# A change to a kernel

A Trainium2 kernel in Tile. Each change is traced through the code before it is run; then its result is given, and at the end why.

## The inputs

From the reference program:

~~~python
kernel_name = 'mk_conv_preact_d2_conv_nchw64_e1c7c7'
def setup_inputs(seed: int = 0):
    np.random.seed(seed)
    _w = jnp.asarray
    def _rec_inputs():
        import jax
        import jax.numpy as jnp
        _gk = jax.random.key(seed)
        x = -0.0006537 + 1.001 * jax.random.normal(jax.random.fold_in(_gk, 1), (4, 64, 96, 96), jnp.float32)
        return x
    x = _rec_inputs()
    def _L0_conv_setup():
        import jax, jax.numpy as jnp
        import numpy as np
        key = jax.random.key(seed)
        ks = jax.random.split(key, 10)
        B, C, H, W = (4, 64, 96, 96)
        C8 = C // 8
        R = C // 16
        s = 0.05
        return {'x': jax.random.normal(ks[0], (B, C, H, W), dtype=jnp.float32), 'wq': jax.random.normal(ks[1], (C8, C), dtype=jnp.float32) * s, 'bq': jnp.zeros((C8,), dtype=jnp.float32), 'wk': jax.random.normal(ks[2], (C8, C), dtype=jnp.float32) * s, 'bk': jnp.zeros((C8,), dtype=jnp.float32), 'wv': jax.random.normal(ks[3], (C, C), dtype=jnp.float32) * s, 'bv': jnp.zeros((C,), dtype=jnp.float32), 'ca_w1': jax.random.normal(ks[4], (R, C), dtype=jnp.float32) * s, 'ca_w2': jax.random.normal(ks[5], (C, R), dtype=jnp.float32) * s}
    _L0_conv_all = _L0_conv_setup()
    _L0_conv_in = {k: v for k, v in _L0_conv_all.items() if k in ('wq', 'bq', 'wk', 'bk', 'wv', 'bv', 'ca_w1', 'ca_w2', )}
    del _L0_conv_all
    def _L1_conv_setup():
        import jax, jax.numpy as jnp
        import numpy as np
        key = jax.random.key(seed)
        ks = jax.random.split(key, 5)
        B, C_in, C_out, H, W, k = (16, 64, 64, 256, 256, 16)
        scale = 1.0 / (C_in * C_out)
        return {'u': jax.random.normal(ks[0], (B, C_in, H, W), dtype=jnp.float32), 'W_pos_re': scale * jax.random.normal(ks[1], (C_in, C_out, k, k), dtype=jnp.float32), 'W_pos_im': scale * jax.random.normal(ks[2], (C_in, C_out, k, k), dtype=jnp.float32), 'W_neg_re': scale * jax.random.normal(ks[3], (C_in, C_out, k, k), dtype=jnp.float32), 'W_neg_im': scale * jax.random.normal(ks[4], (C_in, C_out, k, k), dtype=jnp.float32)}
    _L1_conv_all = _L1_conv_setup()
    _L1_conv_in = {k: v for k, v in _L1_conv_all.items() if k in ('W_pos_re', 'W_pos_im', 'W_neg_re', 'W_neg_im', )}
    del _L1_conv_all
    return {
        "x": x,
        "L0_conv_wq": _L0_conv_in["wq"],
        "L0_conv_bq": _L0_conv_in["bq"],
        "L0_conv_wk": _L0_conv_in["wk"],
        "L0_conv_bk": _L0_conv_in["bk"],
        "L0_conv_wv": _L0_conv_in["wv"],
        "L0_conv_bv": _L0_conv_in["bv"],
        "L0_conv_ca_w1": _L0_conv_in["ca_w1"],
        "L0_conv_ca_w2": _L0_conv_in["ca_w2"],
        "L1_conv_W_pos_re": _L1_conv_in["W_pos_re"],
        "L1_conv_W_pos_im": _L1_conv_in["W_pos_im"],
        "L1_conv_W_neg_re": _L1_conv_in["W_neg_re"],
        "L1_conv_W_neg_im": _L1_conv_in["W_neg_im"],
    }
~~~

## The kernel

This version passes the check below. Parts that the changes do not touch are left out, as marked.

~~~python
from contextlib import ExitStack
import concourse.bass as bass
import concourse.tile as tile
from concourse import mybir
from concourse._compat import with_exitstack
F32 = mybir.dt.float32
F32R = mybir.dt.float32r
AF = mybir.ActivationFunctionType
ALU = mybir.AluOpType
AX = mybir.AxisListType
PSUM = bass.MemoryType.PSUM
P = 128
B, C, H, W = 4, 64, 96, 96
N = H * W
NPAIR = B // 2
C8 = C // 8
R = C // 16
KW = 16
KH = 32
NB = 512
NBLK = N // NB
NCH = N // P
TILES = 2 * NCH
SIZE, HEAD = 7, 4
DIRECT = 12
AHEAD = 6 * SIZE
ALL = NPAIR * NBLK * TILES
ENGINES = {mybir.EngineType.PE, mybir.EngineType.Activation, mybir.EngineType.DVE}
LAG = 8
SIDE = 4
U = KH * KW * 4
UPAD = 4 * SIDE
STRIP = 8 * W
SQ = 32
NSQ = H // SQ
NSTRIP = N // STRIP
ADDED = (6, 8, 10)
GN_EPS = 1e-5
QK = 4 * C8
FIRST = {"wq": P, "wk": P, "wv": C + 2 * C8, "pav": P, "bq": 1, "bk": 1, "low": 2, "nhalf": 1,
         "bv": P, "bqk": 2 * C8}
SECOND = {"w1": 2 * R, "w2": P, "ident": P, "fw": 2 * KW, "fh": 4 * KH, "gh": 2 * H, "gw": 4 * W}
PLACE, _at = {}, 0
for _name, _n in {**FIRST, **SECOND}.items():
    PLACE[_name] = slice(_at, _at + _n)
    _at += _n
NCONST = _at
NFIRST = sum(FIRST.values())
NSLOT = 6
NLATE = 3 * NSQ * P
@with_exitstack
def tile_kernel(ctx: ExitStack, tc: tile.TileContext, x, cst, late, spec, out):
    nc = tc.nc
    xf = x.rearrange("b c h w -> (b c) (h w)")
    outf = out.rearrange("b c h w -> (b c) (h w)")
    const = ctx.enter_context(tc.tile_pool(name="const", bufs=1))
    xpool = ctx.enter_context(tc.tile_pool(name="xpool", bufs=1))
    small = ctx.enter_context(tc.tile_pool(name="small", bufs=2))
    dram = ctx.enter_context(tc.tile_pool(name="dram", bufs=1, space=bass.MemoryType.DRAM))
    cs = const.tile([P, NCONST], F32, tag="cs", name="cs")
    xs = []
    for p in range(NPAIR):
        xt = xpool.tile([P, N], F32, tag=f"x{p}", name=f"x{p}")
        for s in range(9):
            parts = 2 if p == 0 and s == 8 else 1
            for i in range(parts):
                cols = bass.ts(parts * s + i, N // 9 // parts)
                nc.sync.dma_start(xt[:, cols], xf[bass.ts(p, P), cols])
        if p == 0:
            nc.sync.dma_start(cs[:, :NFIRST], cst[:, :NFIRST])
        xs.append(xt)
    nc.sync.dma_start(cs[:, NFIRST:], cst[:, NFIRST:])
    vT = xpool.tile([P, NCH, P], F32, tag="vT", name="vT")
    def named(name, rows=P):
        return cs[:rows, PLACE[name]]
    pav, nhalf, low_sb, ident = named("pav"), named("nhalf"), named("low"), named("ident")
    turn = [0]
    def evacuate(dst, src):
        turn[0] ^= 1
        if turn[0]:
            nc.vector.tensor_copy(dst, src)
        else:
            nc.scalar.copy(dst, src)
    def group_stats(stats, bank, name):
        mv = small.tile([P, 2], F32, tag=f"mv_{name}", name=f"mv_{name}", bufs=1)
        mr = small.tile([P, 2], F32, tag=f"mr_{name}", name=f"mr_{name}")
        t = small.tile([P, 1], F32, tag="t", name=f"t_{name}")
        def first():
            nc.vector.bn_aggr(mv, stats.rearrange("p s k -> p (s k)"))
        def second():
            pm = bank(f"pm_{name}")
            nc.tensor.matmul(pm[:, 0:1], pav, mv[:, 0:1], start=True, stop=True)
            nc.vector.tensor_copy(mr[:, 0:1], pm[:, 0:1])
            d = small.tile([P, 1], F32, tag="d", name=f"d_{name}")
            nc.vector.tensor_tensor(d, mv[:, 0:1], mr[:, 0:1], ALU.subtract)
            nc.vector.scalar_tensor_tensor(t, d, d, mv[:, 1:2], ALU.mult, ALU.add)
        def third():
            pv = bank(f"pv_{name}")
            last = nc.tensor.matmul(pv[:, 0:1], pav, t, start=True, stop=True)
            ve = small.tile([P, 1], F32, tag="ve", name=f"ve_{name}")
            nc.vector.tensor_scalar(ve, pv[:, 0:1], GN_EPS, None, ALU.add)
            nc.gpsimd.tensor_tensor(mr[:, 1:2], ve, nhalf, ALU.pow)
            return last
        return mr, [first, second, third], mv
    def normalize(dst, src, mr):
        nc.vector.tensor_scalar(dst, src, mr[:, 0:1], mr[:, 1:2], ALU.subtract, ALU.mult)
    class Layer1:
        def __init__(self, p, gate, bank, move, queues):
            self.p, self.gate, self.bank, self.move, self.queues = p, gate, bank, move, queues
            self.vd = dram.tile([KH, 32, KW * C], F32, tag=f"vd{p}", name=f"vd_{p}")
            self.vt = None
        def combine(self, s, old):
            cols = bass.ts(s, STRIP)
            nc.vector.scalar_tensor_tensor(xs[self.p][:, cols], xs[self.p][:, cols], self.gate,
                                           old, ALU.mult, ALU.add)
        def spread(self, mr):
            p = self.p
            self.rs = small.tile([P, 3, 2], F32, tag="rs", name=f"rs_{p}")
            pr = self.bank(f"pr_{p}")
            for b in range(2):
                for part in range(2):
                    self.last = nc.tensor.matmul(pr[bass.ts(part, C), bass.ts(b, 2)],
                                                 ident[:, bass.ts(b, C)], mr,
                                                 start=True, stop=True)
            v = pr[:, :4].rearrange("q (b t) -> q t b", t=2)
            m = small.tile([P, 2], F32, tag="m", name=f"m_{p}")
# ... lines 127 to 130 left out
        def constant_mode(self):
            for part in range(2):
                rows = bass.ts(part, C)
                at = self.ut[rows, 2 * part:2 * part + 2]
                nc.vector.tensor_tensor(at, at, self.rs[rows, 2, :], ALU.add)
        def mix(self, q, half):
            pv = self.bank(f"pv_{self.p}_{q}_{half}")
            for k in range(2):
                kw = half * 2 + k
                for g in range(4):
                    at = ((4 * q + g) * KW + SIDE * kw) * 4
                    self.last = nc.tensor.matmul(
                        pv[bass.ts(g, 32), :].rearrange("q (n k o) -> q n k o", n=SIDE, o=C)[
                            :, :, k, :],
                        self.ut[:, at:at + 32],
                        self.wts[4 * q + g].rearrange("q (n k o) -> q n k o", n=SIDE, o=C)[
                            :, :, kw, :], start=True, stop=True)
            vm = self.vms[q].rearrange("q (n m) -> q n m", n=SIDE)
            self.move(vm[:, :, bass.ts(half, 2 * C)], pv.rearrange("q (n m) -> q n m", n=SIDE))
            if half == 0:
                return
            if q < KH // 4 - 1 and self.p == 1:
                self.queues[q % 2].dma_start(
                    self.vd[4 * q:4 * q + 4].rearrange("h s m -> (h s) m"), self.vms[q])
            else:
                for g in (0, 2, 3, 1):
                    stored = self.queues[min(g, 2)].dma_start(
                        self.vd[4 * q + g, :4 * SIDE], self.vms[q][32 * g:32 * g + 4 * SIDE, :])
            if self.p == 0 and q in (5, 7):
                self.back(q)
            elif q == 7:
                with tc.issue_after(stored.ins):
                    self.back(5)
                self.back(7)
        def back(self, q):
            if self.vt is None:
                self.vt = self.place_of_vt()
            row, M = 32 * KW * C, KW // SIDE * C
            first = KH // 2 * (q == 7)
            for b in range(2):
                for slot in range(2):
                    to = 64 * b + 32 * slot + first
                    of = self.vd[first, 2 * slot + b, :]
                    of = bass.AP(tensor=of.tensor, offset=of.offset,
                                 ap=[[row, 16], [4 * KW * C + M, SIDE], [1, M]])
                    self.queues[1 if q == 5 else 2 * slot].dma_start(
                        self.vt[to:to + 16, :].rearrange("h (n m) -> h n m", n=SIDE), of)
    class Hidden(Layer1):
        def __init__(self, p, gate, bank, move, work):
            super().__init__(p, gate, bank, move, (nc.sync,) * 3)
            self.work = work
            self.stats = small.tile([P, 2 * NSTRIP, 6], F32, tag="stats1", name=f"stats1_{p}")
            self.olds, self.xts, self.ah = {}, {}, None
            self.xd = dram.tile([NSTRIP, P, STRIP], F32, tag=f"xd{p}", name=f"xd_{p}")
            self.ad = dram.tile([H, 2 * KW, P], F32, tag=f"ad{p}", name=f"ad_{p}")
            self.zd = dram.tile([H, 2 * KW, 2, C], F32, tag=f"zd{p}", name=f"zd_{p}")
        def more_room(self):
            room = self.work.tile([P, 2 * KW * P], F32, tag="ah", name=f"room_{self.p}")
            rooms = [room[:, bass.ts(i, KW * C)] for i in range(4)]
            self.wts = (self.wts + rooms[:3]) * (KH // 8)
            self.place_of_vt = lambda: rooms[3]
        def fetch(self, s):
            p = self.p
            self.olds[s] = self.work.tile([P, STRIP], F32, tag="old", bufs=2, name=f"old_{p}_{s}")
            nc.sync.dma_start(self.olds[s], xf[bass.ts(p, P), bass.ts(s, STRIP)])
        def result(self, s, x1d):
            cols, old = bass.ts(s, STRIP), self.olds[s]
            if s + 1 < NSTRIP:
                self.fetch(s + 1)
            self.combine(s, old)
            nc.sync.dma_start(x1d[:, cols], xs[self.p][:, cols])
            nc.vector.transpose(old, xs[self.p][:, cols])
            nc.sync.dma_start(self.xd[s], old)
            for i in (2 * s, 2 * s + 1):
                nc.vector.bn_stats(self.stats[:, i, :], xs[self.p][:, bass.ts(i, STRIP // 2)])
        def turned(self, s):
            self.xts[s] = self.work.tile([W, STRIP // W * P], F32, tag="xT", bufs=2,
                                         name=f"xT_{self.p}_{s}")
            for n in range(NSQ):
                nc.sync.dma_start(
                    self.xts[s][bass.ts(n, SQ), :].rearrange("w (h k c) -> w h k c", k=4, c=SQ),
                    self.xd[s].rearrange("(k w) (h n c) -> n w h k c", k=4, n=NSQ, c=SQ)[n])
        def stats_steps(self):
            mr, steps, _ = group_stats(self.stats, self.bank, f"l1_{self.p}")
            return steps + [lambda: self.spread(mr)]
        def along_w(self, m):
            pa = self.bank(f"pa_{self.p}_{m}")
            for g in range(4):
                nc.tensor.matmul(pa[bass.ts(g, 2 * KW), :], named("fw", W),
                                 self.xts[2 * m + g // 2][:, bass.ts(g % 2, NB)],
                                 start=True, stop=True)
            ae = self.work.tile([P, NB], F32, tag="ae", bufs=2, name=f"ae_{self.p}_{m}")
            self.move(ae, pa)
            if self.ah is None:
                self.ah = self.work.tile([P, 2 * KW * P], F32, tag="ah", name=f"ah_{self.p}")
            for g in range(4):
                nc.sync.dma_start(
                    self.ad[16 * m + 4 * g:16 * m + 4 * g + 4].rearrange("i k c -> k i c"),
                    ae[bass.ts(g, 2 * KW), :].rearrange("k (i c) -> k i c", c=P))
            rows = bass.ts(m, 16)
            nc.sync.dma_start(self.ah[rows, :],
                                     self.ad[rows].rearrange("h k c -> h (k c)"))
        def along_h(self, b):
            ah = self.ah.rearrange("h (s k b c) -> h s k b c", k=KW, b=2, c=C)
            u = self.ut[:, :U].rearrange("q (h k n s b) -> q n k h s b", h=KH, n=SIDE, s=2, b=2)
            if b == 0:
                nc.vector.memset(self.ut[:, U:], 0.0)
            pu = self.bank(f"pu_{self.p}_{b}")
            fh = named("fh", H)
            for s in range(2):
                for part in range(2):
                    first = KH * (2 - s - part)
                    for k in range(2):
                        nc.tensor.matmul(pu[bass.ts(2 * part + k, SQ), :], fh[:, first:first + KH],
                                         ah[:H, s, :, b, bass.ts(k, SQ)],
                                         start=(s == 0), stop=(s == 1))
            t = self.work.tile([P, NB], F32, tag="ae", bufs=2, name=f"t_{self.p}_{b}")
            nc.vector.transpose(t, pu)
            t = t.rearrange("q (n k h) -> q n k h", n=SIDE, h=KH)
            lo, hi = slice(0, C), slice(C, P)
            nc.vector.tensor_scalar(u[:, :, :, :, 0, b], t, self.rs[:, 0, b:b + 1], None, ALU.mult)
# ... lines 252 to 255 left out
        def weights(self, rows):
            for h in rows:
                nc.sync.dma_start(self.wts[h], spec[h])
        def back_h(self, e, half):
            first = e * KW + half * (KW // 2)
            ks = slice(first, first + KW // 2)
            pz = self.banks(2)
            for b in range(2):
                rows = bass.ts(b, 2 * KH)
                nc.tensor.matmul(pz[:H, b, :], named("gh")[rows, bass.ts(e, H)],
                                 self.vt[rows, bass.ts(half, KW // 2 * C)], start=True, stop=True)
            for b in range(2):
                zt = self.work.tile([P, NB], F32, tag="ae", bufs=2, name=f"zt_{self.p}_{b}_{first}")
# ... lines 269 to 271 left out
            for j in range(4):
                nc.sync.dma_start(
                    self.z[32 * j + first:32 * j + first + KW // 2, :, :],
                    self.zd[j::4, ks, :, :].rearrange("h k b o -> k h (b o)"))
        def back_w(self, s, x1d):
            cols = bass.ts(s, STRIP)
            old = self.work.tile([P, STRIP], F32, tag="old", bufs=2, name=f"x1_{self.p}_{s}")
            nc.sync.dma_start(old, x1d[:, cols])
            py = self.banks(2)
            for i in range(2):
                for r in range(2):
                    rows, at = bass.ts(r, C), bass.ts(r, 2 * W)
                    for b in range(2):
                        nc.tensor.matmul(py[bass.ts(b, C), r, bass.ts(i, 2 * W)],
                                         self.z[rows, 2 * s + i, bass.ts(b, C)],
                                         named("gw")[rows, at], start=True, stop=True)
            o = old.rearrange("p (i r m) -> p i r m", i=2, r=2)
            nc.vector.tensor_tensor(
                o, py[:, :, :4 * W].rearrange("p r (i m) -> p i r m", i=2), o, ALU.add)
            nc.sync.dma_start(outf[bass.ts(self.p, P), cols], old)
    with tc.tile_pool(name="work", bufs=1) as work, \
            tc.tile_pool(name="kv", bufs=1) as kvp, \
            tc.tile_pool(name="q", bufs=2) as qp, \
            tc.tile_pool(name="att", bufs=1) as attp, \
            tc.tile_pool(name="ps_s", bufs=1, space=PSUM) as ps_s:
        banks = ps_s.tile([P, 8, NB], F32, tag="banks", name="banks")
        spare = [0]
        at = attp.tile([P, 14, NB], F32, tag="at", name="at")
        kT = kvp.tile([P, NBLK, 2, P], F32R, tag="kT", name="kT")
        split = [dram.tile([NBLK, QK, 3, NB], F32, tag=f"qk{p}", name=f"qk_{p}") for p in range(NPAIR)]
        stage = work.tile([P, 2 * KW * P], F32, tag="ah", name="stage").rearrange(
            "p (s m) -> p s m", m=NB // 2)
        def bank_a(name):
            return banks[:, spare[0], :]
        projected = [None]
        attended = [None]
        mark = [None]
        def low_or_high(dst, u, h, is_low):
            mark[0] = nc.vector.scalar_tensor_tensor(dst, h.bitcast(F32), is_low, u,
                                                     ALU.mult, ALU.add)
        def key_matmuls(p, s, side=0):
            pp = bank_a(f"pk_{p}_{s}")[:, bass.ts(side, NB // 2)]
            for e in range(2):
                cols = bass.ts(e, P // 2)
                projected[0] = nc.tensor.matmul(
                    pp[cols, :], named("wk")[:, cols],
                    xs[p][:, bass.ts(2 * s + e, NB // 2)], start=True, stop=True)
            return pp
        def key_splits(p, s, pp, ahead=False):
            shape = [P, NB // 2]
            u = qp.tile(shape, F32, tag="turned", name=f"full_k_{p}_{s}")
            h = qp.tile(shape, F32R, tag="t", name=f"high_k_{p}_{s}", bufs=1)
            if ahead:
                both(u, h, pp, named("bk"))
            else:
                nc.vector.tensor_scalar(u, pp, named("bk"), None, ALU.add)
                nc.vector.tensor_copy(h, u)
            low_or_high(kT[:, s, :, :], u.rearrange("p (m h) -> p h m", h=2),
                        h.rearrange("p (m h) -> p h m", h=2), low_sb[:, 1:2])
        def both(u, h, pp, bias):
            nc.scalar.activation(u, pp, AF.Identity, bias=bias)
            nc.vector.tensor_copy(h, u)
        def keys(p, s):
            key_splits(p, s, key_matmuls(p, s))
        def values_of(p, s, width=C + 2 * C8):
# ... lines 337 to 347 left out
            def values():
                for b in range(2):
                    nc.vector.tensor_tensor(
                        vT[:, 4 * s:4 * s + 4, bass.ts(b, C)].rearrange(
                            "p (h a) m -> p a h m", h=2),
                        pp[:, b, :, :C].rearrange("p (a h) m -> p a h m", h=2),
                        named("bv")[:, :C].unsqueeze(1).unsqueeze(1).to_broadcast([P, 2, 2, C]),
                        ALU.add)
            if width == C:
                return values
            u = qp.tile([P, 2, 4, 2 * C8], F32, tag="u", name=f"u_{p}_{s}")
# ... lines 359 to 364 left out
            def rest():
                t = qp.tile([P, 3, 2, 2, QK], F32R, tag="t", name=f"t_{p}_{s}", bufs=1)
# ... lines 367 to 376 left out
                turned = qp.tile([P, 3, 2, NB // 8], F32, tag="turned", name=f"turned_{p}_{s}")
# ... lines 378 to 385 left out
        def known_keys(p, s):
            come = stage[:, s % 16, :]
            for r in range(4):
                nc.gpsimd.dma_start(come[bass.ts(r, QK), :],
                                    split[p][s][:, r % 2, bass.ts(r // 2, NB // 2)])
            return lambda: nc.vector.tensor_copy(
                kT[:, s, :, :], come.rearrange("p (m h) -> p h m", h=2))
        def queries(p, n):
            q = qp.tile([P, NB], F32R, tag="q", name=f"q_{p}_{n}")
            for i in range(8):
                nc.sync.dma_start(
                    q[bass.ts(i, QK // 2), :].bitcast(F32),
                    split[p][n][bass.ts(i // 2 % 2, QK // 2), 2, :])
            return q
        def first_queries():
            pq = bank_a("pq_first")
            projected[0] = nc.tensor.matmul(pq, named("wq"), xs[0][:, :NB], start=True, stop=True)
            q = qp.tile([P, NB], F32R, tag="q", name="q_first")
            def splits():
                qu, qh = at[:, 12, :], at[:, 13, :].bitcast(F32R)
                both(qu, qh, pq, named("bq"))
                low_or_high(q, qu, qh, low_sb[:, 0:1])
            return q, splits
        def energies(t):
            for i in range(total[t] - sizes[t], total[t]):
                r = 32 * (i % 4)
                nc.tensor.matmul(banks[:, bank_of(i), :],
                                 kT[r:r + 32, i % TILES // 8, i // 4 % 2, :],
                                 ask[i // TILES][r:r + 32, :], start=True, stop=True)
        def bank_of(i):
            return order[burst[i]][i - total[burst[i]] + sizes[burst[i]]]
        def parts(t):
            head = heads[t]
            for lo, part in ((0, order[t][:head]), (head, order[t][head:])):
                if part:
                    yield 7 * (t % 2) + lo, min(part), len(part)
        def place(i):
            of, bank, _ = next(p for p in parts(burst[i]) if p[1] <= bank_of(i) < p[1] + p[2])
            return of + bank_of(i) - bank
        def sigmoids(t):
            for of, bank, n in parts(t):
                nc.scalar.activation(at[:, of:of + n, :], banks[:, bank:bank + n, :], AF.Sigmoid)
        def values_times(t):
            h = done[t - 1] if t else 0
            while h < done[t]:
                n = 1 if h % 2 or h + 1 == done[t] else 2
                yield h // 2, slice(h % 2 * NB // 2, (h % 2 + n) * NB // 2)
                h += n
# ... lines 434 to 448 left out
        def stats_of(p):
            stats = small.tile([P, NBLK, 6], F32, tag="stats", name=f"stats0_{p}")
            mr, steps, mv = group_stats(stats, bank_a, f"l0_{p}")
            each = [lambda s=s: nc.vector.bn_stats(stats[:, s, :], xs[p][:, bass.ts(s, NB)])
                    for s in range(NBLK)]
            norm = [lambda s=s: normalize(xs[p][:, bass.ts(s, NB)], xs[p][:, bass.ts(s, NB)], mr)
                    for s in range(NBLK)]
            return each + steps, norm, mv
        sums = [small.tile([P, NBLK], F32, tag=f"sums{p}", name=f"sums_{p}") for p in range(2)]
        maxs = [small.tile([P, NBLK], F32, tag=f"maxs{p}", name=f"maxs_{p}") for p in range(2)]
        def after(p):
            f = small.tile([P, 2], F32, tag="f", name=f"f_{p}")
            hid = small.tile([2 * R, 2], F32, tag="hid", name=f"hid_{p}")
            gate = small.tile([P, 1], F32, tag="gate", name=f"gate_{p}")
            def means():
                tot = small.tile([P, 1], F32, tag="tot", name=f"tot_{p}")
                nc.vector.tensor_reduce(tot, sums[p], AX.X, ALU.add)
                nc.vector.tensor_scalar(f[:, 0:1], tot, 1.0 / N, None, ALU.mult)
                nc.vector.tensor_reduce(f[:, 1:2], maxs[p], AX.X, ALU.max)
            def hidden():
                ph = bank_a(f"ph_{p}")
                nc.tensor.matmul(ph[:2 * R, 0:2], named("w1"), f, start=True, stop=True)
                nc.vector.tensor_scalar(hid, ph[:2 * R, 0:2], 0.0, None, ALU.max)
            def gates():
                pg = bank_a(f"pg_{p}")
                projected[0] = nc.tensor.matmul(pg[:, 0:2], named("w2", 2 * R), hid,
                                                start=True, stop=True)
                gsum = small.tile([P, 1], F32, tag="gsum", name=f"gsum_{p}")
                nc.vector.tensor_reduce(gsum, pg[:, 0:2], AX.X, ALU.add)
                nc.scalar.activation(gate, gsum, AF.Sigmoid)
            return gate, [means, hidden, gates], f
        def warm(s, n=NB // 2):
            nc.tensor.matmul(banks[:, 7, :n], xs[0][:, s * NB:s * NB + P], xs[0][:, s * NB:s * NB + n],
                             start=True, stop=True)
        table = small.tile([P, 1], F32, tag="t", name="table")
# ... lines 484 to 514 left out
        def end(t, step):
            ends.setdefault(t, []).append(step)
        def arrive(t, p, s):
            come = []
            end(t, lambda: come.append(known_keys(p, s)))
            end(t + (2 if p == 0 else 6), lambda: come[0]())
        chain, ready, started = [], [0], [0]
        def follow(own, step, wait=1, since=0):
            chain.append((own, step, wait, since))
        early = []
        def fetch():
            held = xpool.tile([P, N], F32, tag="x0", name="w_early")
            early.extend(held[:, bass.ts(i, KW * C)] for i in range(9))
            for i, w in enumerate(early):
                nc.gpsimd.dma_start(w, spec[NSLOT + i])
        def second_layer(first):
            gate, steps, _ = after(0)
            end(first, steps[0])
            for step in steps[1:]:
                follow(True, step, 2)
            l1 = Hidden(0, gate, bank_a, lambda dst, src: nc.vector.tensor_copy(dst, src), work)
            l1.banks = lambda n: banks[:, spare[0]:spare[0] + n, :]
            x1d = dram.tile([P, N], F32, tag="x1", name="x1d")
            end(first + 3, lambda: l1.fetch(0))
            for s in range(NSTRIP):
                end(first + 7 + 6 * s, lambda s=s: l1.result(s, x1d))
                end(first + 9 + 6 * s, lambda s=s: l1.turned(s))
            for m in range(H // 16):
                follow(True, lambda m=m: l1.along_w(m), 1, 22 + 12 * m)
            stats = l1.stats_steps()
            follow(None, stats[0])
            for step in stats[1:]:
                follow(True, step, 2)
            def workspace():
                ws = xpool.tile([P, N], F32, tag="x0", name="ws")
                l1.ut = ws[:, :U + UPAD]
                rows = [ws[:, U + UPAD + KW * C * i:U + UPAD + KW * C * (i + 1)]
                        for i in range(6)]
                l1.wts = rows[:5]
                l1.vms = [rows[5]] * (KH // 4)
                l1.z = ws[:, U + UPAD:U + UPAD + 3072].rearrange("q (h m) -> q h m", m=P)
                l1.weights(range(5))
            def more_room():
                l1.more_room()
                l1.weights(range(5, 8))
                l1.constant_mode()
            def mixing(q, half):
                l1.mix(q, half)
                if half and q + 2 < KH // 4:
                    l1.weights(range(4 * q + 8, 4 * q + 12))
            follow(None, workspace)
            for b in range(2):
                follow(True, lambda b=b: l1.along_h(b), 2)
            follow(None, more_room)
            for q in range(KH // 4):
                for half in range(2):
                    follow(True, lambda q=q, half=half: mixing(q, half), 2)
            for i in range(4):
                follow(2, lambda i=i: l1.back_h(i // 2, i % 2), 4 if i else 7)
            for s in range(NSTRIP):
                follow(2, lambda s=s: l1.back_w(s, x1d), 4 if s else 9)
            follow(None, fetch, 30)
# ... lines 577 to 583 left out
        def bank_order(few, odd, n):
            if way < 0:
                odd = not odd
            if few:
                a = [4, 5, 6, 3, 2, 1]
            elif n == HEAD:
                a = [4, 5, 6, 7, 3, 2, 1] if odd else [3, 4, 5, 6, 2, 1, 0]
            else:
                a = [5, 6, 7, 4, 3, 2, 1] if odd else [4, 5, 6, 3, 2, 1, 0]
                if way > 0 and n:
                    a[4:] = a[:3:-1]
            return a if way > 0 else [7 - bank for bank in a]
# ... lines 596 to 666 left out
        T = len(sizes)
# ... lines 668 to 672 left out
        with tc.manual_schedule(engines=ENGINES):
# ... lines 674 to 678 left out
            for t in range(T):
# ... lines 680 to 689 left out
                at_work = next((i for i in range(old, len(items)) if sum(
                    c.stop - c.start for _, c in items[:i]) >= heads[min(t + 1, T - 1)] * NB // 2), len(items))
                attend(items[old:at_work])
                i, put_by = 0, []
                for size, step in together.get(t, ()):
                    spare[0] = min(order[t + 1][i:i + size])
                    i += size
                    put_by += [step() or (lambda: None)]
                attend(items[at_work:])
                for step in put_by:
# ... lines 700 to 707 left out
        with tc.issue_after(attended[0].ins):
            for n in (NB, NB // 2):
                nc.tensor.matmul(banks[:, 3, :n], cs[:, :P], cs[:, :n], start=True, stop=True)
        for step in steps:
            step()
    with tc.tile_pool(name="tail", bufs=1, reuse_waits="tile") as tail, \
            ExitStack() as banks:
        def psum(name, bufs=1):
            return banks.enter_context(
                tc.tile_pool(name=name, bufs=bufs, space=PSUM, reuse_waits="tile"))
        def place_of(tag, name):
            return tail.tile([P, KW * C], F32, tag=tag, name=name)
        def weight(tag, h):
            wts[h] = place_of(tag, f"w_{h}")
            nc.gpsimd.dma_start(wts[h], spec[h])
        wts = {NSLOT + i: w for i, w in enumerate(early)}
        for h in range(NSLOT - 4):
            weight(f"w{h}", h)
        lc = tail.tile([P, NLATE], F32, tag="late", name="lc")
        nc.gpsimd.dma_start(lc, late)
        fw = lc[:, :NSQ * P]
        fh = lc[:, NSQ * P:3 * NSQ * P].rearrange("q (s m) -> q s m", s=2)
        w_mid = tail.tile([P, 4 * KW * C], F32, tag="z", name="w_mid")
        for i in range(4):
            wts[NSLOT - 4 + i] = w_mid[:, bass.ts(i, KW * C)]
            nc.gpsimd.dma_start(wts[NSLOT - 4 + i], spec[NSLOT - 4 + i])
        def occupy(n, behind, pool):
            pd = pool.tile([P, NB], F32, tag="idle", bufs=1, name=f"idle_{behind.ins.name}")
            with tc.issue_after(behind.ins):
                for _ in range(n):
                    nc.tensor.matmul(pd, cs[:, :P], cs[:, :NB], start=True, stop=True)
        small_bank = psum("ps_m")
        l1 = Layer1(1, gate, lambda name: small_bank.tile([P, NB], F32, tag="m", name=name),
                    evacuate, (nc.sync, nc.gpsimd, nc.scalar))
        l1.wts = wts
        occupy(4, projected[0], small_bank)
        x1 = xs[1]
        mr, steps, mv = group_stats(None, l1.bank, "l1_1")
        nc.vector.scalar_tensor_tensor(mv[:, 0:1], f[:, 0:1], gate, mv1[:, 0:1], ALU.mult, ALU.add)
        less = small.tile([P, 1], F32, tag="less", name="less")
        nc.vector.tensor_scalar(less, mv[:, 0:1], -1.0, None, ALU.mult)
        squares = small.tile([P, NSTRIP], F32, tag="squares", name="squares")
        pa_bank, pu_bank = psum("ps_w"), psum("ps_u")
        pu = [pu_bank.tile([P, NB], F32, tag=f"u{b}", name=f"pu_{b}") for b in range(2)]
        along_h = []
        for s in ADDED:
            cols = bass.ts(s, STRIP)
            nc.scalar.activation(x1[:, cols], x1[:, cols], AF.Copy, scale=gate)
            nc.gpsimd.dma_start(x1[:, cols], again[:, cols], accum_op=ALU.add)
        for s in range(NSTRIP):
            cols = bass.ts(s, STRIP)
            if s not in ADDED:
                l1.combine(s, again[:, cols])
            xt = place_of(f"t{s % 4}", f"xt_{s}")[:, :STRIP]
            nc.vector.transpose(xt, x1[:, cols])
            nc.scalar.activation(again[:, cols], x1[:, cols], AF.Square, bias=less,
                                 accum_out=squares[:, s:s + 1])
            n, i = divmod(s, NSTRIP // NSQ)
            if i == 0:
                pa = pa_bank.tile([P, 2 * NB], F32, tag="a", name=f"pa_{n}", bufs=2)
            v = xt.rearrange("q (h n c) -> q n h c", n=NSQ, c=SQ)
            for k in range(NSQ):
                last = nc.tensor.matmul(pa[:, bass.ts(i, STRIP // NSQ)], fw[:, bass.ts(k, P)],
                                        v[:, k], start=(k == 0), stop=(k == NSQ - 1))
# ... lines 772 to 782 left out
            if n == 0:
                along_h[0](0)
                along_h[0](1)
        with tc.issue_after(last.ins):
            along_h[1](1)
        var = small.tile([P, 1], F32, tag="var", name="var")
        nc.vector.tensor_reduce(var, squares, AX.X, ALU.add)
        nc.vector.tensor_scalar(mv[:, 1:2], var, 1.0 / N, None, ALU.mult)
        steps[1]()
# ... lines 792 to 794 left out
        for i in range(9):
            h = NSLOT + 9 + i
            wts[h] = again[:, bass.ts(i, KW * C)]
            nc.gpsimd.dma_start(wts[h], spec[h])
        late_rows = iter(range(NSLOT + 18, KH))
        for tag in ("t2", "t3", "t1", "a0", "a1", "a2"):
            weight(tag, next(late_rows))
        l1.spread(mr)
        occupy(4, l1.last, small_bank)
        l1.ut = tail.tile([P, U + UPAD], F32, tag="u", name="u_1")
        nc.vector.memset(l1.ut[:, U:], 0.0)
        u = l1.ut[:, :U].rearrange("q (h k n s b) -> q n k h s b", n=SIDE, s=2, b=2, h=KH)
        lo, hi = slice(0, C), slice(C, P)
        t = place_of("s", "t")
        for b in range(2):
            tb = t[:, bass.ts(b, NB)]
            nc.vector.transpose(tb, pu[b].rearrange("q (c k) -> q k c", k=KW))
            tb = tb.rearrange("q (n k h) -> q n k h", n=SIDE, h=KH)
            nc.scalar.activation(u[:, :, :, :, 0, b], tb, AF.Copy, scale=l1.rs[:, 0, b:b + 1])
            nc.vector.tensor_scalar(u[lo, :, :, :, 1, b], tb[hi], l1.rs[hi, 1, b:b + 1], None,
                                    ALU.mult)
            nc.vector.tensor_scalar(u[hi, :, :, :, 1, b], tb[lo], l1.rs[lo, 0, b:b + 1], None,
                                    ALU.mult)
        l1.constant_mode()
        for tag in ("t0", "s"):
            weight(tag, next(late_rows))
        l1.vms = [tail.tile([P, KW * C], F32, tag="vm", bufs=4, name=f"vm_{q}")
                  for q in range(KH // 4)]
        banks.close()
        mix_bank = psum("ps_v", 1)
        l1.bank = lambda name: mix_bank.tile([P, NB], F32, tag="v", name=name, bufs=7)
        l1.place_of_vt = lambda: place_of("w0", "vt")
        gh = tail.tile([P, 2 * P], F32, tag="gh", name="gh_in_fours")
        nc.vector.memset(gh, 0.0)
        for e in range(2):
            nc.vector.tensor_copy(
                gh[:, bass.ts(e, P)].rearrange("q (j i) -> q j i", j=4)[:, :, :H // 4],
                named("gh")[:, bass.ts(e, H)].rearrange("q (i j) -> q j i", j=4))
        for q in range(KH // 4):
            l1.mix(q, 0)
            l1.mix(q, 1)
        occupy(9, l1.last, mix_bank)
        banks.close()
        pz_bank, NO = psum("ps_z"), C // 4
        pz = [[pz_bank.tile([P, NB], F32, tag=f"z{b}{i}", name=f"pz_{b}_{i}") for i in range(4)]
              for b in range(2)]
        for i in range(4):
            for e in range(2):
                for b in range(2):
                    last = nc.tensor.matmul(
                        pz[b][i][:, bass.ts(e, KW * NO)], gh[bass.ts(b, 2 * KH), bass.ts(e, P)],
                        l1.vt[bass.ts(b, 2 * KH), :].rearrange("q (k o) -> q k o", o=C)[
                            :, :, bass.ts(i, NO)], start=True, stop=True)
        z = tail.tile([P, P, SQ], F32, tag="z", name="z_1")
        for i in range(4):
            for b in range(2):
                nc.vector.transpose(z[:, b * C + i * NO:b * C + (i + 1) * NO, :],
                                    pz[b][i].rearrange("q (k o) -> q o k", o=NO))
        banks.close()
        py_bank = psum("ps_y", 3)
        occupy(2, last, py_bank)
        for s in range(NSTRIP):
            py = py_bank.tile([P, 2, NB], F32, tag="y", name=f"py_{s}")
            for i in range(2):
                for r in range(2):
                    rows = bass.ts(r, C)
                    nc.tensor.matmul(py[:, r, bass.ts(i, 2 * W)], z[rows, :, 2 * s + i],
                                     named("gw")[rows, bass.ts(r, 2 * W)], start=True, stop=True)
            cols = bass.ts(s, STRIP)
            o = x1[:, cols].rearrange("q (i r m) -> q i r m", i=2, r=2)
            nc.vector.tensor_tensor(
                o, py[:, :, :4 * W].rearrange("q r (i m) -> q i r m", i=2), o, ALU.add)
            (nc.sync, nc.scalar)[s % 2].dma_start(outf[bass.ts(1, P), cols], x1[:, cols])
def _constants(l0):
    import numpy as np
    kh = np.r_[0:KH // 2, H - KH // 2:H]
    kw = np.arange(KW)
    tw = 2 * np.pi * ((np.arange(W)[:, None] * kw) % W) / W
    th = 2 * np.pi * ((np.arange(H)[:, None] * kh) % H) / H
    cw, sw, ch, sh = np.cos(tw), np.sin(tw), np.cos(th), np.sin(th)
    ortho = 1.0 / np.sqrt(H * W)
    twice = np.where(kw == 0, 1.0, 2.0)[:, None] * ortho
    row = np.arange(P)
    a = np.zeros((P, NCONST), np.float32)
    def put(name, what, rows=slice(0, P)):
        a[rows, PLACE[name]] = what
# ... lines 881 to 885 left out
    for b in range(2):
        rows = slice(b * C, (b + 1) * C)
        at = PLACE["wv"].start
        for i, w in enumerate(("wv", "wq", "wk")):
            n = len(l0[w])
            a[rows, at:at + n] = l0[w].T
            at += n
        for i, w in enumerate(("bq", "bk")):
            at = PLACE["bqk"].start + i * C8
            a[:, at:at + C8] = l0[w][None, :]
        a[rows, PLACE["w1"].start + b * R:PLACE["w1"].start + (b + 1) * R] = l0["ca_w1"].T
        a[b * R:(b + 1) * R, PLACE["w2"].start + b * C:PLACE["w2"].start + (b + 1) * C] = \
            l0["ca_w2"].T
    put("bv", np.tile(l0["bv"], 2)[None, :])
    put("pav", np.kron(np.eye(P // 2), np.full((2, 2), 0.5)))
    put("low", -np.stack([row % 2, row // 16 % 2], 1))
    put("nhalf", -0.5)
    put("ident", np.eye(P))
    put("fw", np.concatenate([cw, -sw], 1) * ortho, slice(0, W))
    put("fh", np.concatenate([-ch, sh, ch, -sh], 1), slice(0, H))
    gh = [np.concatenate([ch.T, -sh.T], 0), np.concatenate([sh.T, ch.T], 0)]
    put("gh", np.tile(np.concatenate(gh, 1), (2, 1)))
    put("gw", np.kron(np.eye(4), np.concatenate([twice * cw.T, -twice * sw.T], 0)))
    fw = np.concatenate([cw, -sw], 1) * ortho
    b = [np.kron(np.eye(4), fw[n * SQ:(n + 1) * SQ]) for n in range(NSQ)]
    for c, s in ((ch, sh), (sh, -ch)):
        for n in range(NSQ):
            rows = slice(n * SQ, (n + 1) * SQ)
            m = np.concatenate([np.kron(np.eye(2), c[rows]), np.kron(np.eye(2), s[rows])], 1)
            b.append(np.tile(m, (2, 1)))
    return a, np.concatenate(b, 1).astype(np.float32)
def kernel(**inputs):
    import numpy as np
    import concourse.bacc as bacc
    from concourse.bass_utils import run_bass_kernel_spmd
    given = {k: np.asarray(a) for k, a in inputs.items()}
    l0 = {k[len("L0_conv_"):]: a for k, a in given.items() if k.startswith("L0_conv_")}
    rows = [np.stack([given[f"L1_conv_W_{s}_re"], given[f"L1_conv_W_{s}_im"]])
            .transpose(3, 0, 1, 4, 2) for s in ("pos", "neg")]
    cst, late = _constants(l0)
    sent = {
        "x": given["x"],
        "cst": cst,
        "late": late,
        "spec": np.concatenate(rows).reshape(KH, P, KW * C),
    }
    nc = bacc.Bacc("TRN2", target_bir_lowering=False, num_devices=1)
    arrays, args = {}, []
    for name, a in sent.items():
        arrays[f"in_{name}_dram"] = np.ascontiguousarray(a)
        args.append(nc.dram_tensor(f"in_{name}_dram", a.shape, mybir.dt.from_np(a.dtype),
                                   kind="ExternalInput").ap())
    args.append(nc.dram_tensor("out_0_dram", (B, C, H, W), F32, kind="ExternalOutput").ap())
    with tile.TileContext(nc) as tc:
        tile_kernel(tc, *args)
    r = run_bass_kernel_spmd(nc, [arrays], core_ids=[0])
    return r.results[0]["out_0_dram"]
~~~

## The check

Each version is built for the chip and then run in the instruction-level simulator with its race detector on. The run must end, and the outputs must be finite and agree with the reference within bounds. A version can fail by a data race, a semaphore race, a deadlock, NaN or inf, wrong values, a read of memory that it has not written, or a refusal by the build. The simulator fills memory that was never written with NaN and refuses most reads of bytes that still belong to an earlier tile. Tile gives a tile its slot at its first write; tiles of one tag take their slots in the order in which the code first writes them, while other ready work may be reordered; a deadlock over slots is found when the kernel is built.

## Change 1, to the kernel above

~~~diff
--- before.py
+++ after.py
@@ -48,6 +48,8 @@
 NFIRST = sum(FIRST.values())
 NSLOT = 6
 NLATE = 3 * NSQ * P
+NPICK = 2
+PICK = P + 4 * (NPICK - 1)
 @with_exitstack
 def tile_kernel(ctx: ExitStack, tc: tile.TileContext, x, cst, late, spec, out):
     nc = tc.nc
@@ -149,32 +151,46 @@
             self.move(vm[:, :, bass.ts(half, 2 * C)], pv.rearrange("q (n m) -> q n m", n=SIDE))
             if half == 0:
                 return
-            if q < KH // 4 - 1 and self.p == 1:
-                self.queues[q % 2].dma_start(
-                    self.vd[4 * q:4 * q + 4].rearrange("h s m -> (h s) m"), self.vms[q])
-            else:
-                for g in (0, 2, 3, 1):
-                    stored = self.queues[min(g, 2)].dma_start(
+            if self.p == 0 or q < KH // 4 - NPICK:
+                for g in range(4):
+                    queue = self.queues[2 if q == KH // 4 - NPICK - 1 and g > 1 else 0]
+                    stored = queue.dma_start(
                         self.vd[4 * q + g, :4 * SIDE], self.vms[q][32 * g:32 * g + 4 * SIDE, :])
             if self.p == 0 and q in (5, 7):
-                self.back(q)
-            elif q == 7:
+                self.back(KH // 2 * (q == 7), KH // 2, self.queues[0])
+            if self.p == 1 and q == 4:
+                self.vt = self.place_of_vt()
+                nc.vector.memset(self.vt, 0.0)
+                self.back(0, KH // 2, self.queues[1])
+            if self.p == 1 and q == KH // 4 - NPICK - 1:
                 with tc.issue_after(stored.ins):
-                    self.back(5)
-                self.back(7)
-        def back(self, q):
+                    self.back(KH // 2, KH // 2 - 4 * NPICK, self.queues[0])
+        def pick(self, picks):
+            last = KH // 4 - 1
+            pd = [self.bank(f"picked_{n}") for n in range(SIDE)]
+            for q in range(last - NPICK + 1, last + 1):
+                for n in range(SIDE):
+                    at = n * PICK + 4 * (last - q)
+                    self.last = nc.tensor.matmul(
+                        pd[n][:, :KW // SIDE * C], picks[:, at:at + P],
+                        self.vms[q][:, bass.ts(n, KW // SIDE * C)],
+                        start=(q == last - NPICK + 1), stop=(q == last))
+            for n in range(SIDE):
+                cols = bass.ts(n, KW // SIDE * C)
+                nc.vector.tensor_tensor(self.vt[:, cols], pd[n][:, :KW // SIDE * C],
+                                        self.vt[:, cols], ALU.add)
+        def back(self, first, rows, queue):
             if self.vt is None:
                 self.vt = self.place_of_vt()
             row, M = 32 * KW * C, KW // SIDE * C
-            first = KH // 2 * (q == 7)
             for b in range(2):
                 for slot in range(2):
                     to = 64 * b + 32 * slot + first
                     of = self.vd[first, 2 * slot + b, :]
                     of = bass.AP(tensor=of.tensor, offset=of.offset,
-                                 ap=[[row, 16], [4 * KW * C + M, SIDE], [1, M]])
-                    self.queues[1 if q == 5 else 2 * slot].dma_start(
-                        self.vt[to:to + 16, :].rearrange("h (n m) -> h n m", n=SIDE), of)
+                                 ap=[[row, rows], [4 * KW * C + M, SIDE], [1, M]])
+                    queue.dma_start(
+                        self.vt[to:to + rows, :].rearrange("h (n m) -> h n m", n=SIDE), of)
     class Hidden(Layer1):
         def __init__(self, p, gate, bank, move, work):
             super().__init__(p, gate, bank, move, (nc.sync,) * 3)
@@ -185,7 +201,7 @@
             self.ad = dram.tile([H, 2 * KW, P], F32, tag=f"ad{p}", name=f"ad_{p}")
             self.zd = dram.tile([H, 2 * KW, 2, C], F32, tag=f"zd{p}", name=f"zd_{p}")
         def more_room(self):
-            room = self.work.tile([P, 2 * KW * P], F32, tag="ah", name=f"room_{self.p}")
+            room = xpool.tile([P, 2 * KW * P], F32, tag="ah", name=f"room_{self.p}")
             rooms = [room[:, bass.ts(i, KW * C)] for i in range(4)]
             self.wts = (self.wts + rooms[:3]) * (KH // 8)
             self.place_of_vt = lambda: rooms[3]
@@ -222,7 +238,7 @@
             ae = self.work.tile([P, NB], F32, tag="ae", bufs=2, name=f"ae_{self.p}_{m}")
             self.move(ae, pa)
             if self.ah is None:
-                self.ah = self.work.tile([P, 2 * KW * P], F32, tag="ah", name=f"ah_{self.p}")
+                self.ah = xpool.tile([P, 2 * KW * P], F32, tag="ah", name=f"ah_{self.p}")
             for g in range(4):
                 nc.sync.dma_start(
                     self.ad[16 * m + 4 * g:16 * m + 4 * g + 4].rearrange("i k c -> k i c"),
@@ -299,7 +315,7 @@
         at = attp.tile([P, 14, NB], F32, tag="at", name="at")
         kT = kvp.tile([P, NBLK, 2, P], F32R, tag="kT", name="kT")
         split = [dram.tile([NBLK, QK, 3, NB], F32, tag=f"qk{p}", name=f"qk_{p}") for p in range(NPAIR)]
-        stage = work.tile([P, 2 * KW * P], F32, tag="ah", name="stage").rearrange(
+        stage = xpool.tile([P, 2 * KW * P], F32, tag="ah", name="stage").rearrange(
             "p (s m) -> p s m", m=NB // 2)
         def bank_a(name):
             return banks[:, spare[0], :]
@@ -525,8 +541,10 @@
         def fetch():
             held = xpool.tile([P, N], F32, tag="x0", name="w_early")
             early.extend(held[:, bass.ts(i, KW * C)] for i in range(9))
+            held = xpool.tile([P, 2 * KW * P], F32, tag="ah", name="w_mid")
+            early.extend(held[:, bass.ts(i, KW * C)] for i in range(4))
             for i, w in enumerate(early):
-                nc.gpsimd.dma_start(w, spec[NSLOT + i])
+                nc.gpsimd.dma_start(w, spec[NSLOT + i - (13 if i > 8 else 0)])
         def second_layer(first):
             gate, steps, _ = after(0)
             end(first, steps[0])
@@ -720,17 +738,15 @@
         def weight(tag, h):
             wts[h] = place_of(tag, f"w_{h}")
             nc.gpsimd.dma_start(wts[h], spec[h])
-        wts = {NSLOT + i: w for i, w in enumerate(early)}
+        wts = {NSLOT + i - (13 if i > 8 else 0): w for i, w in enumerate(early)}
+        lc = tail.tile([P, NLATE], F32, tag="late", name="lc")
+        nc.gpsimd.dma_start(lc, late[:, :NLATE])
+        fw = lc[:, :NSQ * P]
+        fh = lc[:, NSQ * P:3 * NSQ * P].rearrange("q (s m) -> q s m", s=2)
         for h in range(NSLOT - 4):
             weight(f"w{h}", h)
-        lc = tail.tile([P, NLATE], F32, tag="late", name="lc")
-        nc.gpsimd.dma_start(lc, late)
-        fw = lc[:, :NSQ * P]
-        fh = lc[:, NSQ * P:3 * NSQ * P].rearrange("q (s m) -> q s m", s=2)
-        w_mid = tail.tile([P, 4 * KW * C], F32, tag="z", name="w_mid")
-        for i in range(4):
-            wts[NSLOT - 4 + i] = w_mid[:, bass.ts(i, KW * C)]
-            nc.gpsimd.dma_start(wts[NSLOT - 4 + i], spec[NSLOT - 4 + i])
+        picks = tail.tile([P, SIDE * PICK], F32, tag="pick", name="picks")
+        nc.gpsimd.dma_start(picks, late[:, NLATE:])
         def occupy(n, behind, pool):
             pd = pool.tile([P, NB], F32, tag="idle", bufs=1, name=f"idle_{behind.ins.name}")
             with tc.issue_after(behind.ins):
@@ -819,7 +835,7 @@
         for tag in ("t0", "s"):
             weight(tag, next(late_rows))
         l1.vms = [tail.tile([P, KW * C], F32, tag="vm", bufs=4, name=f"vm_{q}")
-                  for q in range(KH // 4)]
+                  for q in range(4)] + early[:4]
         banks.close()
         mix_bank = psum("ps_v", 1)
         l1.bank = lambda name: mix_bank.tile([P, NB], F32, tag="v", name=name, bufs=7)
@@ -833,7 +849,8 @@
         for q in range(KH // 4):
             l1.mix(q, 0)
             l1.mix(q, 1)
-        occupy(9, l1.last, mix_bank)
+        l1.pick(picks)
+        occupy(1, l1.last, mix_bank)
         banks.close()
         pz_bank, NO = psum("ps_z"), C // 4
         pz = [[pz_bank.tile([P, NB], F32, tag=f"z{b}{i}", name=f"pz_{b}_{i}") for i in range(4)]
@@ -845,7 +862,7 @@
                         pz[b][i][:, bass.ts(e, KW * NO)], gh[bass.ts(b, 2 * KH), bass.ts(e, P)],
                         l1.vt[bass.ts(b, 2 * KH), :].rearrange("q (k o) -> q k o", o=C)[
                             :, :, bass.ts(i, NO)], start=True, stop=True)
-        z = tail.tile([P, P, SQ], F32, tag="z", name="z_1")
+        z = xpool.tile([P, P, SQ], F32, tag="ah", name="z_1")
         for i in range(4):
             for b in range(2):
                 nc.vector.transpose(z[:, b * C + i * NO:b * C + (i + 1) * NO, :],
@@ -913,6 +930,13 @@
             rows = slice(n * SQ, (n + 1) * SQ)
             m = np.concatenate([np.kron(np.eye(2), c[rows]), np.kron(np.eye(2), s[rows])], 1)
             b.append(np.tile(m, (2, 1)))
+    for n in range(SIDE):
+        pick = np.zeros((P, PICK))
+        for g in range(4):
+            for slot in range(2):
+                for i in range(2):
+                    pick[32 * g + 4 * n + 2 * slot + i, 64 * i + 32 * slot + KH - 4 + g] = 1.0
+        b.append(pick)
     return a, np.concatenate(b, 1).astype(np.float32)
 def kernel(**inputs):
     import numpy as np
~~~

### Trace

1. Hunks in order.
 - `NPICK = 2` and `PICK = 132` are new.
 - `mix` changes which rows of `vd` are stored, on which queue, and when `back` runs.
 - `pick` is new, with four PSUM tiles of `self.bank`.
 - `back` takes `first, rows, queue`.
 - Tag `ah` moves from `work` to `xpool` for `stage`, `ah` and `room`.
 - `fetch` adds `w_mid` in tag `ah`, and `early` grows to 13 entries.
 - The tail remaps `wts`, moves `lc`, loads `picks` and drops tail tag `z`.
 - `l1.vms` takes `early[:4]`. `l1.pick` is called and `occupy` goes from 9 to 1.
 - `z_1` moves to `xpool` tag `ah`. The host array `late` gains four matrices.

2. Do the weight rows keep their identities? For i=0..8, `NSLOT + i` gives 6..14. For i=9, 6+9-13=2, and i=12 gives 5. The DMA and the `wts` map use the same expression. Rows 0 and 1 come from `weight(f"w{h}", h)`. Rows 15..23 come from `NSLOT + 9 + i`, and `late_rows` starts at 24: six tags and then two reach 31. All 32 are present, each written under its own name.

3. Tag `ah` in `xpool`, one slot: order `stage`, `ah_0`, `room_0`, `w_mid`, `z_1`. Each is 4096 floats (2·16·128, and 128·32). `room_0` is last read by `wts` in `mix` and by `back_h` through `rooms[3]`. `fetch` is queued by `follow(None, fetch, 30)` after all `back_w` steps, so the writers of `w_mid` have only earlier work to wait for. `w_mid` holds rows 2..5, read in `mix` of q=0 and 1. `z_1` is first written after `pick` and the `pz` matmuls, and nothing before `w_mid`'s release depends on it. Could the slots form a cycle? Every wait points backwards in the traced order, so no.

4. Space, attention phase: xpool 110592, cs 6464, printed `small` tags about 4096, `ah` 16384, `old` 6144, `xT` 8192, `ae` 4096, kT 18432, the q pool about 9728, `at` 28672. The sum is 212800 of about 208 KiB, unchanged, since `ah` only changes pools. It also bounds unseen `small` tiles at under 192 bytes.

 Tail phase: xpool with `ah` 126976, cs 6464, `small` up to 4288. Ten `place_of` tags (w0, w1, t0..t3, a0..a2, s) take 40960, `late` 4608, `u` 8256, `vm` 16384, `gh` 1024 and `pick` 2112. The sum is 211072, which leaves about 1,700 bytes. It fits on the printed tags; the omitted tail lines may name others, but the old 16384-byte `z` tag went away in exchange for `ah`.

5. `late` layout. `NLATE` = 1152 = nine blocks of 128 columns. The four new blocks have 132 each, 528 in total. `picks` is `[P, 528]` and reads `late[:, NLATE:]`, 528 columns. `lc` reads the first 1152. `late` is declared by `a.shape`. The counts agree.

6. `mix` for p=1. q=0..5 store rows 4q..4q+3, slots 0..15. q=5 uses `queues[2]` for g=2,3. Slots 16..31 are no longer stored; are they read? `back` starts at slot 2·slot+b (at most 3) and steps 4 slots for n up to 3, so the maximum is 15. The column moves by M=256 with n. No unwritten byte is read.

7. `back` for p=1. At q=4, `back(0, 16, queues[1])` reads rows 0..15, from q=0..3. At q=5, `back(16, 8, ...)` reads rows 16..23, from q=4 and 5. The stores precede both in trace order. The Trainium skill's DMA page warns that one queue does not order a DMA reading another's output; Tile tracks the accesses to `vd` and supplies the semaphore wait across sync, gpsimd and scalar. `issue_after(stored.ins)` names a scalar-queue instruction while the block issues on sync, so it adds no edge and cannot make a cycle.

8. `vt` at p=1 is first written by `memset` at q=4 in tag `w0`, whose earlier tile is weight row 0, last read at q=0. DMAs then fill 64b+32slot+0..15 and +16..23. Rows +24..31 hold 0. `back` finds `self.vt` set and does not replace it. For p=0, q=5 gives first 0 and q=7 gives first 16, both with 16 rows on sync, as the old arithmetic gave.

9. `vms[4..7]` are `early[0..3]`, rows 6, 7, 8 and 9. Rows 6 and 7 are read at q=1, rows 8 and 9 at q=2. The first overwrite is at q=4 and the last at q=7, so each weight is dead by then and the write-after-read is within tracked tiles. `vm_0..3` use four slots, one each. Are `vms[6]` and `vms[7]` intact at `pick`? Nothing else writes those slices afterwards.

10. `pick` indices. A one stands at row 32g+4n+2slot+i, column 64i+32slot+28+g. The window begins at 4(7-q), so output row = 64i+32slot+4q+g. For q=7, g=3, i=1, slot=1 it is 127. For q=6, g=0, i=0, slot=0 it is 24, with window 4..131 inside 132. `back` would have placed slot 2·slot+b+4n of row h at 64b+32slot+h, columns n·256; this is the same map. Source row 32g+4n+2slot+b matches the `(h k n s b)` order of `ut`.

11. Could a zero in `picks` multiply NaN? The contraction covers all 128 rows of `vms`, rows 32g+16..31 included. They come from 32-column slices of `ut`. The last slice starts at (31·16+12)·4=2032 and ends at 2064=U+16, and `memset(l1.ut[:, U:])` covers the pad. `half` 0 and 1 together write all four 256-column groups. The products stay finite.

12. PSUM. The `v` tag has 7 slots and `idle` one: 8 banks. `pick` holds four tiles at once, first written n=0..3 in code order. For each n, q=6 has `start=True` and q=7 `stop=True`. The Trainium skill's PSUM page says a second `first_mm` in the same bank × quadrant clears the open group's bits; here the four open groups sit in four banks. Output width is 256.

13. The closing add has one PSUM input, `pd[n]`, and one SBUF input, `vt`, both fp32 from partition 0 with an SBUF output: legal on VectorE. Every row of `vt` and `pd` is written. Rows already loaded by DMA receive sums of zeros. `pz` reads `vt` afterwards, on a tracked dependency.

14. `occupy(1, l1.last, mix_bank)` follows the last pick matmul on its own engine. After `banks.close()`, the `ps_z` tiles wait for the earlier tiles. Fewer idle matmuls remove no data wait.

15. Weighing: no fault follows from the printed lines. The riskiest access is `pick` reading full 128-row `vms` tiles and adding into a partly loaded `vt`. It is closed by `pick[32 * g + 4 * n + 2 * slot + i, 64 * i + 32 * slot + KH - 4 + g]` and `nc.vector.memset(self.vt, 0.0)`. The remaining doubt is the tight tail space and the omitted lines. The forecast is that the version should pass.

Verdict before the run: it passes the check (chance of passing: 87 in 100).

### Result

The version passed the check. It also gave the right result on a Trainium2 chip.

## Why change 1 passed

A near version deadlocked:

~~~text
DeadlockException: Deadlock detected!
Tile w_mid_12687 (needed by I-12700, InstDMACopy from kernel.py::547) is waiting for a slot of tag 'ah' of pool 'xpool' (bufs=1); all of that tag's slots are held by w_mid_12686.
Tile vt_15610 (needed by I-15611, InstMemset from kernel.py::163) is waiting for a slot of tag 'w0' of pool 'tail' (bufs=1); all of that tag's slots are held by w_0_15270.
If the tiles on a line above must be live at the same time, raise bufs= for their tag or give some of them another tag.
  line 963, in kernel: with tile.TileContext(nc) as tc:
~~~

From that version to this one:

~~~diff
--- before.py
+++ after.py
@@ -542,6 +542,6 @@
             held = xpool.tile([P, N], F32, tag="x0", name="w_early")
             early.extend(held[:, bass.ts(i, KW * C)] for i in range(9))
-            early.extend(xpool.tile([P, 4 * KW * C], F32, tag="ah", name="w_mid")[
-                :, bass.ts(i, KW * C)] for i in range(4))
+            held = xpool.tile([P, 2 * KW * P], F32, tag="ah", name="w_mid")
+            early.extend(held[:, bass.ts(i, KW * C)] for i in range(4))
             for i, w in enumerate(early):
                 nc.gpsimd.dma_start(w, spec[NSLOT + i - (13 if i > 8 else 0)])
~~~

The new place most easily broken is `fetch`, where weight rows 2 to 5 enter the one-slot tag `ah`. All four must stay live until `mix` reads rows 2 and 3 at q=0 and rows 4 and 5 at q=1. Here `held = xpool.tile([P, 2 * KW * P], F32, tag="ah", name="w_mid")` runs once, and the generator only slices it: one tile of 16384 bytes, four views.

The near version had `xpool.tile([P, 4 * KW * C], ...)` in the element of the generator, which Python evaluates on every trip. That made four whole tiles of tag `ah`, each with a different quarter in use. The message names the pair: `w_mid_12687` waits for the slot held by `w_mid_12686`. The first holds row 2 until `mix` at q=0. That same `mix` also needs row 3, in the second tile, so the release lies behind the waiting DMA.

The second line likely follows: row 0 (`w_0_15270`) is also read in `mix` at q=0, which cannot finish without row 3, so `vt_15610`, cleared by `nc.vector.memset(self.vt, 0.0)`, never gets `w0`.

The deciding rule comes from the message together with the code: with `bufs=1`, tiles live together cannot share a tag. The near version gave no program; the present one also ran right on the chip.

The trace in hindsight. Step 3 decided it: it lists one `w_mid` in tag `ah`, between `room_0` and `z_1`, and finds no forward wait. It did not quote the single `held` allocation or ask how often `xpool.tile` is evaluated, which is the exact point on which the near version failed; step 15 put the main risk in `pick` instead. Steps 3 and 4 rested partly on left-out lines: the chain after `fetch`, unseen `small` tiles and unseen tail tags. The pass settles that the build finds room and no slot cycle, and that the `pick` map gives right values; the correct chip run supports those values independently of the simulator.

To carry over. When a change carves several weight views from a `bufs=1` tag, count how often the `tile()` call is evaluated, especially inside a generator or comprehension. If more than one such tile must be live for the same consumer, the build deadlocks over the slot.
